# A change to a kernel

A Trainium2 kernel in raw Bass. Each change is traced through the code before it is run; then its result is given, and at the end why.

## The inputs

From the reference program:

~~~python
kernel_name = 'mk_audio_tower_d1_tok_audfeat256_r4_9af0e5'
~~~

The reference program's inputs, by name, type and shape:

~~~text
x: float32 [128, 125, 64]
L0_tok_w: float32 [5, 1, 64]
L0_tok_b: float32 [64]
L0_tok_gamma: float32 [64]
L0_tok_beta: float32 [64]
L0_tok_alpha: float32 [64]
L0_attn_A_log: float32 [16]
L0_attn_D_param: float32 [64]
L0_attn_scale: float32 [64]
L0_attn_W_dt: float32 [64, 64]
L0_attn_b_dt: float32 [64]
L0_attn_W_B: float32 [16, 64]
L0_attn_b_B: float32 [16]
L0_attn_W_C: float32 [16, 64]
L0_attn_b_C: float32 [16]
L0_ffn_Wr: float32 [64, 64]
L0_ffn_br: float32 [64]
L0_ffn_W1: float32 [64, 64, 128]
L0_ffn_b1: float32 [64, 128]
L0_ffn_W2: float32 [64, 128, 64]
L0_ffn_b2: float32 [64, 64]
~~~

## The kernel

This version passes the check below. Parts that the changes do not touch are left out, as marked.

~~~python
from contextlib import ExitStack
import concourse.bass as bass
from concourse import mybir
F32 = mybir.dt.float32
I32 = mybir.dt.int32
U32 = mybir.dt.uint32
ALU = mybir.AluOpType
ACT = mybir.ActivationFunctionType
AX_X = mybir.AxisListType.X
P = 128
T_IN = 125
C = 64
TAPS = 5
L = 63
GL = 7
NG = L // GL
CHUNKS = 3
GPC = NG // CHUNKS
CL = GL * GPC
N = 16
S = L + 1
DC = 16
NDC = C // DC
U = DC * S
BANK = 512
E = 64
# ... lines 27 to 29 left out
ROW = 68
TILES = PAIRS // P + E - 1
TPG = 3
GROUPS = TILES // TPG
NOWHERE = 99999.0
EPS_GN = 0.001
EPS_LN = 1e-05
# ... lines 37 to 47 stand in the diff
    return k + 1 - dve_upto(k)
class Chain:
    def __init__(self, eng, sem, at=0):
        self.eng, self.sem, self.at = eng, sem, at
    def link(self, ins):
        ins.then_inc(self.sem, 1)
        self.at = self.at + 1
        self.eng.wait_ge(self.sem, self.at)
def build(nc, x, w, b, gamma, beta, alpha, A_log, D_param, scale, W_dt, b_dt, W_B, b_B, W_C, b_C,
          Wr, br, W1, b1, W2, b2, out):
    sorted_rows = nc.dram_tensor("sorted_rows", (TILES * P, ROW), F32, kind="Internal").ap()
    expert_out = nc.dram_tensor("expert_out", (PAIRS, C), F32, kind="Internal").ap()
    with ExitStack() as ctx:
        def sb(name, shape, dt=F32):
            return ctx.enter_context(nc.sbuf_tensor(name, shape, dt))
        def sem(name):
            return ctx.enter_context(nc.semaphore(name))
        XPAIRS = L + 2
        x_w1 = sb("x_w1", [P, XPAIRS * P])
        hg = sb("hg", [P, L, C])
        xp1 = sb("xp1", [P, L, ROW])
        dt_xp2 = sb("dt_xp2", [P, L * ROW])
        xt = sb("xt", [P, XPAIRS * P])
        us_lg = sb("us_lg", [P, C * S])
        bc = sb("bc", [P, 2 * N, S])
        w2s = sb("w2s", [P, E * C])
        w_ring = sb("w_ring", [P, 4, U])
        hh_ring = sb("hh_ring", [P, 5, U])
        ident = sb("ident", [P, P])
# ... lines 77 to 84 left out
        vecs = sb("vecs", [P, 6, C])
        a_log = sb("a_log", [P, N])
        a_exp = sb("a_exp", [P, 4, N])
        eps = sb("eps", [P, 3])
        stats = sb("stats", [P, NG, 6])
        gn = sb("gn", [P, 4])
        ln_s = sb("ln_s", [P, 4, CL])
        pad_rows = sb("pad_rows", [P, TPG, ROW])
        mx = sb("mx", [P, L, 8])
        mi = sb("mi", [P, L, 8], U32)
        top = sb("top", [P, 7, L])
        iota_e = sb("iota_e", [P, E])
        iota_e_i = sb("iota_e_i", [P, E], I32)
        small = sb("small", [P, 10, E])
        small_i = sb("small_i", [P, E], I32)
        slot_i = sb("slot_i", [P, 2, L], I32)
        tile_no_i = sb("tile_no_i", [P, 2], I32)
        tile_no = sb("tile_no", [P, 2])
        tile_e = sb("tile_e", [P, 2])
        te = sb("te", [1, 2 * P], I32)
        out_idx = sb("out_idx", [P, 2, TPG], I32)
        uT = xt[0:C + 1, 0:3 * GL * P].rearrange("p (k n) -> p k n", k=3)
        dt = dt_xp2[:, 0:C * S]
        xp2 = dt_xp2[:, :].rearrange("p (l r) -> p l r", r=ROW)
        tmp = xt[:, 0:C * S]
# ... lines 110 to 127 stand in the diff
        o += 2 * TPG * P
        y_e = us_lg[:, o:o + 2 * TPG * C].rearrange("p (k t d) -> p k t d", k=2, d=C)
        o += 2 * TPG * C
        w1_e = us_lg[0:C + 1, o:o + 2 * TPG * HID].rearrange("p (k t n) -> p k t n", k=2, n=HID)
        y1 = xt[:, 0:L * C].rearrange("p (l d) -> p l d", d=C)
        y2 = xt[:, L * C:2 * L * C].rearrange("p (l d) -> p l d", d=C)
        ps = ctx.enter_context(nc.psum_tensor("ps", [P, 8, BANK], F32))
        def banks(a, n):
            return ps[:, a:a + n, :].rearrange("p k n -> p (k n)")
        s_x = [sem(f"s_x{g}") for g in range(NG)]
# ... lines 138 to 148 left out
        s_consts = sem("s_consts")
# ... lines 150 to 156 left out
        s_dve = sem("s_dve")
        s_act = sem("s_act")
        s_gnvar = sem("s_gnvar")
        s_gnsd = sem("s_gnsd")
        s_cen = sem("s_cen")
        s_sq = sem("s_sq")
        s_var = sem("s_var")
        s_sd = sem("s_sd")
        s_ln = sem("s_ln")
        s_uT = sem("s_uT")
        s_uTc = sem("s_uTc")
        s_proj = sem("s_proj")
        s_projc = sem("s_projc")
        s_us = sem("s_us")
        s_aexp = sem("s_aexp")
        s_acols = sem("s_acols")
        s_bdiv = sem("s_bdiv")
        s_lnp = sem("s_lnp")
        s_dt = sem("s_dt")
        s_r0 = sem("s_r0")
        s_up = sem("s_up")
# ... lines 178 to 181 left out
        s_b = sem("s_b")
        s_h = sem("s_h")
        s_hcv = sem("s_hcv")
# ... lines 185 to 191 stand in the diff
        s_ediff = sem("s_ediff")
        s_eexp = sem("s_eexp")
        s_gate = sem("s_gate")
# ... lines 195 to 197 left out
        s_tot = sem("s_tot")
        s_te = sem("s_te")
        s_teT = sem("s_teT")
# ... lines 201 to 207 stand in the diff
        s_relu = sem("s_relu")
        s_yps = sem("s_yps")
        s_ye = sem("s_ye")
        s_idx = sem("s_idx")
        s_sc = [sem(f"s_sc{k}") for k in range(2)]
        s_yl = [sem(f"s_yl{k}") for k in range(CHUNKS)]
# ... lines 214 to 219 left out
        def settle(eng):
            eng.sem_inc(s_settled, 1)
        block = ctx.enter_context(nc.Block())
        @block.sync
        def _(sp):
# ... lines 225 to 236 left out
            for g in range(NG):
                sp.wait_ge(s_x[g], 16)
                sp.sem_inc(s_xready, 1)
            sp.wait_ge(s_pool, 7)
            sp.dma_start(sorted_rows.rearrange("(p k t) r -> p k (t r)", p=P, t=TPG),
                         pad_rows[:, :, :].rearrange("p t r -> p (t r)").unsqueeze(1).broadcast_to(
                             [P, GROUPS, TPG * ROW])).then_inc(s_padw, 16)
            sp.dma_start(w2s[:, :].rearrange("k (e d) -> k e d", e=E), W2.rearrange("e k d -> k e d")
                         ).then_inc(s_moew, 16)
            sp.dma_start(wr[0:C, :], Wr).then_inc(s_moew, 16)
            sp.dma_start(wr[C:C + 1, :], br.rearrange("(a e) -> a e", a=1)).then_inc(s_moew, 16)
            sp.wait_ge(s_xT, NG)
            sp.dma_start(w1s[0:C, :].rearrange("k (e h) -> k e h", e=E), W1.rearrange("e k h -> k e h")
                         ).then_inc(s_moew, 16)
            sp.dma_start(w1s[C:C + 1, :], b1.rearrange("(a e) h -> a (e h)", a=1)).then_inc(s_moew, 16)
# ... lines 252 to 264 stand in the diff
            for c in range(CHUNKS):
                for k, y in enumerate((y1, y2)):
                    sp.dma_start(y[:, c * CL:(c + 1) * CL, :], eo[k, :, c * CL:(c + 1) * CL, :]
                                 ).then_inc(s_yl[c], 16)
            for c in range(CHUNKS):
                sp.wait_ge(s_fin, c + 1)
                sp.dma_start(out[:, c * CL:(c + 1) * CL, :], hg[:, c * CL:(c + 1) * CL, :]
                             ).then_inc(s_out, 16)
            sp.wait_ge(s_out, 16 * CHUNKS)
        @block.gpsimd
        def _(pool):
# ... lines 276 to 290 left out
            pool.iota(iota_e_i[:, :], [[1, E]], base=0, channel_multiplier=0).then_inc(s_consts, 1)
            pool.iota(tile_no_i[:, :], [[P, 2]], base=0, channel_multiplier=1).then_inc(s_consts, 1)
            pool.iota(slot_i[:, 0, :], [[1, L]], base=0, channel_multiplier=L).then_inc(s_consts, 1)
            pool.iota(slot_i[:, 1, :], [[1, L]], base=TOK, channel_multiplier=L).then_inc(s_consts, 1)
            pool.memset(us3[:, :, 0:1], 0.0).then_inc(s_consts, 1)
            scale_b = vecs[:, 5, :].unsqueeze(2).broadcast_to([P, C, CL])
            pool.wait_ge(s_vecs, 16 * 6)
            for c in range(CHUNKS):
                pool.wait_ge(s_ln, c + 1)
                pool.tensor_tensor(us3[:, :, 1 + c * CL:1 + (c + 1) * CL],
                                   xp1[:, c * CL:(c + 1) * CL, 0:C].rearrange("p l d -> p d l"),
# ... lines 302 to 313 stand in the diff
                    elif not last:
# ... lines 315 to 331 stand in the diff
            make_w(0, 1)
            with pool.Fori(0, NDC - 1) as c:
                chunk(c, False)
            chunk(NDC - 1, True)
            pool.wait_ge(s_padw, 16)
# ... lines 337 to 344 stand in the diff
            def scatter(k):
                settle(pool)
                for t in range(TPG):
                    pool.indirect_dma_start(
                        out=expert_out, out_offset=bass.IndirectOffsetOnAxis(ap=out_idx[:, k, t:t + 1], axis=0),
                        in_=y_e[:, k, t, :], in_offset=None, bounds_check=PAIRS - 1, oob_is_err=False
                    ).then_inc(s_sc[k], 16)
            with pool.Fori(0, GROUPS // 2) as q:
                for k in range(2):
                    pool.wait_ge(s_idx, 2 * q + k + 1 + ROWS_CR)
                    pool.wait_ge(s_ye, 2 * q + k + 1 + ROWS_CR)
                    scatter(k)
            pool.wait_ge(s_idx, GROUPS + ROWS_CR)
            pool.wait_ge(s_ye, GROUPS + ROWS_CR)
            scatter(0)
        @block.tensor
        def _(pe):
            def x_transposes(g, k):
                pe.wait_ge(s_xready, g + 1)
                t = banks(2 * k, 2)
                for j in range(GL):
                    last = pe.transpose(t[:, j * P:(j + 1) * P],
                                        x_w1[:, (GL * g + 1 + j) * P:(GL * g + 2 + j) * P], ident[:, :])
                last.then_inc(s_xT, 1)
            def conv(g, k):
                o = ps[:, 6 + [0, 1, 0][k], :]
                for j in range(GL + 2):
                    lo, hi = max(j - 2, 0), min(j, GL - 1)
                    m = lo - (j - 2)
                    last = pe.matmul(o[:, lo * C:(hi + 1) * C], xt[:, (GL * g + j) * P:(GL * g + j + 1) * P],
                                     wconv[:, m:m + hi - lo + 1, :],
                                     start=(j == 0), stop=(j == GL + 1), skip_group_check=True)
                last.then_inc(s_conv, 1)
# ... lines 378 to 390 stand in the diff
                conv(g, k)
            pe.wait_ge(s_wproj, 16 * 6)
            pe.transpose(ps[0:C + 1, 0, 0:NPROJ], wst[:, :], ident[0:NPROJ, 0:NPROJ]).then_inc(s_wT, 1)
            pe.wait_ge(s_wcat, 1)
            pe.wait_ge(s_y, NG)
            def project(first, weights, width, done, copied):
                for c in range(CHUNKS):
                    pe.wait_ge(s_ln, first + c + 1)
                    if first + c > 0:
                        pe.wait_ge(s_uTc, GPC * (first + c))
                    for k in range(GPC):
                        t = banks(2 * k, 2)
                        for j in range(GL):
                            last = pe.transpose(t[0:C + 1, j * P:(j + 1) * P],
                                                xp1[:, (GPC * c + k) * GL + j, 0:C + 1], ident[:, :])
                        last.then_inc(s_uT, 1)
                    for k in range(GPC):
                        pe.wait_ge(s_uTc, GPC * (first + c) + k + 1)
                        if c + k > 0:
                            pe.wait_ge(copied, GPC * c + k)
                        t = banks(6, 2)
                        for j in range(GL):
                            last = pe.matmul(t[:, j * P:j * P + width], uT[:, k, j * P:(j + 1) * P], weights,
                                             start=True, stop=True)
                        last.then_inc(done, 1)
            project(0, wcat[:, :], NPROJ, s_proj, s_projc)
# ... lines 417 to 440 stand in the diff
            pe.wait_ge(s_cnt, 2)
            pe.matmul(ps[:, 0, 0:E], ones[:, :], small[:, 1, :], start=True, stop=True).then_inc(s_tot, 1)
            pe.matmul(ps[:, 1, 0:E], tri[:, :], small[:, 1, :], start=True, stop=True).then_inc(s_tot, 1)
            pe.wait_ge(s_te, 2)
            for j in range(2):
                last = pe.transpose(ps[0:1, 2, j * P:(j + 1) * P], tile_e[:, j:j + 1], ident[:, :])
            last.then_inc(s_teT, 1)
            pe.wait_ge(s_tei, 1)
            pe.wait_ge(s_b2, 16)
            def rows_T(g, slot, k, landed):
                pe.wait_ge(s_rows[slot], landed)
                pe.wait_ge(s_rTc, g + 1)
                for t in range(TPG):
# ... lines 454 to 467 stand in the diff
                    o = ps[:, 4 + k, t * C:(t + 1) * C]
                    pe.matmul(o, hT_e[:, k, t * P:(t + 1) * P], w2s[:, bass.ds(es[t] * C, C)],
                              start=True, stop=False)
# ... lines 471 to 487 stand in the diff
            act.dma_start(wcol[0:C, 1:2], w[2, 0, :].rearrange("(c a) -> c a", a=1)).then_inc(s_wcol, 16)
            act.dma_start(wcol[C:P, 2:3], w[1, 0, :].rearrange("(c a) -> c a", a=1)).then_inc(s_wcol, 16)
            act.dma_start(wcol[0:C, 2:3], w[0, 0, :].rearrange("(c a) -> c a", a=1)).then_inc(s_wcol, 16)
            for i, v in enumerate((b, gamma, beta, alpha, D_param, scale)):
# ... lines 492 to 495 left out
            with act.Fori(0, CHUNKS) as c:
                for k in range(GPC):
                    g = GPC * c + k
                    act.wait_ge(s_xT, g + 1)
                    settle(act)
                    act.activation(xt[:, bass.ds((GL * g + 1) * P, GL * P)], banks(2 * k, 2)[:, 0:GL * P],
                                   ACT.Copy).then_inc(s_xTc, 1)
            act.wait_ge(s_wT, 1)
            act.activation(wcat[:, :], ps[0:C + 1, 0, 0:NPROJ], ACT.Copy).then_inc(s_wcat, 1)
            act.wait_ge(s_gnvar, 1)
            act.activation(gn[:, 2:3], gn[:, 1:2], ACT.Sqrt, bias=eps[:, 0:1]).then_inc(s_gnsd, 1)
            def norm_chunk(n):
                act.wait_ge(s_cen, n + 1)
                act.activation(sq, cen, ACT.Square).then_inc(s_sq, 1)
# ... lines 510 to 544 stand in the diff
                    settle(act)
                    act.activation(banks(6, 2), d, ACT.Tanh, scale=a_exp[:, 2, k:k + 1]).then_inc(s_th, 1)
                    act.wait_ge(s_h, c * N + k - 1 + H_CR)
# ... lines 548 to 560 stand in the diff
                act.wait_ge(s_hid, g - 1 + HID_CR)
                settle(act)
                for t in range(TPG):
                    e = act.value_load(te[0:1, bass.ds(TPG * g + t, 1)], min_val=0, max_val=E - 1)
                    act.activation(w1_e[:, k, t, :], w1s[:, bass.ds(e * HID, HID)], ACT.Copy)
                act.wait_ge(s_rT, g + 1)
                act.activation(xT_e[:, k, :], ps[0:C + 1, k, 0:TPG * P], ACT.Copy).then_inc(s_rTc, 1)
            act.wait_ge(s_moew, 16 * 5)
            act.wait_ge(s_tei, 1)
# ... lines 570 to 574 left out
        def _(dve):
# ... lines 576 to 597 left out
            with dve.Fori(0, CHUNKS) as c:
                for k in range(GPC):
# ... lines 600 to 602 left out
                    dve.tensor_tensor(y, ps[:, 6 + [0, 1, 0][k], 0:GL * C].rearrange("p (l d) -> p l d", d=C),
                                      vecs[:, 0:1, :].broadcast_to([P, GL, C]), ALU.add).then_inc(s_y, 1)
                    dve.wait_ge(s_y, g + 1)
                    dve.bn_stats(stats[:, bass.ds(g, 1), :].rearrange("p a s -> p (a s)"),
                                 y.rearrange("p l d -> p (l d)")).then_inc(s_dve, 1)
            ch.at = 7 + NG
            dve.wait_ge(s_dve, ch.at)
# ... lines 610 to 658 stand in the diff
            dve.tensor_scalar(a_exp[:, 2, :], a_exp[:, 0, :], -0.5, None, ALU.mult).then_inc(s_acols, 1)
            dve.reciprocal(a_exp[:, 3, :], a_exp[:, 0, :]).then_inc(s_acols, 1)
            dve.wait_ge(s_acols, 4)
# ... lines 662 to 682 stand in the diff
                    wv = w_ring[:, k % 4, :]
                    dA = banks(2 + 2 * (k % 2), 2)
                    dve.wait_ge(s_w, i + 1)
                    dve.wait_ge(s_th, i + 1)
                    dve.tensor_tensor(wv, banks(6, 2), wv, ALU.mult).then_inc(s_g, 1)
# ... lines 688 to 695 left out
                    dve.wait_ge(s_b, i + 1)
                    dve.tensor_tensor_scan(hh_ring[:, k % 2, :], dA, wv, 0.0, ALU.mult, ALU.add
# ... lines 698 to 741 stand in the diff
            dve.tensor_copy(cnt[:, 0:1], upto[:, 0:1]).then_inc(s_cnt, 1)
            dve.tensor_tensor(cnt[:, 1:E], upto[:, 1:E], upto[:, 0:E - 1], ALU.subtract).then_inc(s_cnt, 1)
            dve.wait_ge(s_tot, 2)
            tiles, ends, before, base, zero = (small[:, i, :] for i in (3, 4, 5, 6, 9))
            dve.memset(zero, 0.0).then_inc(s_dve, 1)
# ... lines 747 to 752 left out
            for j in range(2):
                ch.link(dve.tensor_scalar(small[:, 7 + j, :], ends, tile_no[:, j:j + 1], None, ALU.is_le))
                dve.tensor_reduce(tile_e[:, j:j + 1], small[:, 7 + j, :], AX_X, ALU.add).then_inc(s_te, 1)
            ch.link(dve.tensor_tensor(before, ends, tiles, ALU.subtract))
            ch.link(dve.scalar_tensor_tensor(out=before, in0=before, scalar=float(P), in1=ps[:, 1, 0:E],
                                             op0=ALU.mult, op1=ALU.add))
            dve.tensor_scalar(base[:, 0:1], before[:, 0:1], -1.0, None, ALU.add).then_inc(s_dve, 1)
# ... lines 760 to 766 stand in the diff
            ch.at = ch.at + 3
            dve.wait_ge(s_eexp, 1)
            ch.link(dve.tensor_scalar(top[:, 4, :], top[:, 1, :], 1.0, None, ALU.add))
            ch.link(dve.reciprocal(top[:, 5, :], top[:, 4, :]))
            dve.tensor_copy(xp1[:, :, C + 2:C + 3], top[:, 5, :].unsqueeze(2)).then_inc(s_gate, 1)
# ... lines 772 to 806 stand in the diff
                ch.link(dve.tensor_tensor(h, h, y1[:, c * CL:(c + 1) * CL, :], ALU.add))
                dve.tensor_tensor(h, h, y2[:, c * CL:(c + 1) * CL, :], ALU.add).then_inc(s_fin, 1)
# ... lines 809 to 827 left out
~~~

## The check

Each version is built for the chip and then run in the instruction-level simulator with its race detector on. The run must end, and the outputs must be finite and agree with the reference within bounds. A version can fail by a data race, a semaphore race, a deadlock, NaN or inf, wrong values, a read of memory that it has not written, or a refusal by the build. The simulator fills memory that was never written with NaN and refuses most reads of bytes that still belong to an earlier tile.

## Change 1, to the kernel above

~~~diff
--- before.py
+++ after.py
@@ -37,11 +37,12 @@
 DT_MIN = 1e-19
 DT_RESTART = 1e18
 NPROJ = C + 2 * N
-DVE_HC = (3, 7, 11, 15)
+DVE_HC = (2, 5, 8, 10, 13, 15)
 NV = len(DVE_HC)
 NPL = N - NV
 H_CR, HCV_CR, HCP_CR, ADD_CR, G_CR, H2_CR = 4, 1, 1, 2, 1, 1
-ROWS_CR, HID_CR, RTC_CR, YPS_CR = 3, 2, 2, 2
+RING = 6
+ROWS_CR, HID_CR, RTC_CR, YPS_CR = RING, 2, 2, 2
 def dve_upto(k):
     return sum(j in DVE_HC for j in range(k + 1)) - sum(j + N in DVE_HC for j in range(k + 1, 0))
 def pool_upto(k):
@@ -110,18 +111,20 @@
         up = xt[:, C * S:2 * C * S]
         us3 = us_lg[:, :].rearrange("p (d s) -> p d s", s=S)
         logits = us_lg[:, 0:L * E].rearrange("p (l e) -> p l e", e=E)
-        mask1 = xt[:, 0:E * L].rearrange("p (e l) -> p e l", l=L)
+        hh_flat = hh_ring[:, :, :].rearrange("p k n -> p (k n)")
+        gtmp = hh_flat[:, 0:CL * C].rearrange("p (l d) -> p l d", d=C)
+        mask1 = hh_flat[:, 0:E * L].rearrange("p (e l) -> p e l", l=L)
         mask2 = xt[:, C * S:C * S + E * L].rearrange("p (e l) -> p e l", l=L)
         w_flat = w_ring[:, :, :].rearrange("p k n -> p (k n)")
         b2s = w_flat[0:1, 0:E * C]
         cen = w_flat[:, 0:CL * C].rearrange("p (l d) -> p l d", d=C)
         sq = w_flat[:, CL * C:2 * CL * C].rearrange("p (l d) -> p l d", d=C)
-        rank = hh_ring[:, :, :].rearrange("p k n -> p (k n)")[:, 0:E * L]
+        rank = xt[:, 0:E * L]
         rank3 = rank.rearrange("p (e l) -> p e l", l=L)
         w1s = x_w1[0:C + 1, 0:E * HID]
         o = 0
-        rows_in = us_lg[:, 0:3 * TPG * ROW].rearrange("p (k t r) -> p k t r", k=3, r=ROW)
-        o += 3 * TPG * ROW
+        rows_in = us_lg[:, 0:RING * TPG * ROW].rearrange("p (k t r) -> p k t r", k=RING, r=ROW)
+        o += RING * TPG * ROW
         xT_e = us_lg[0:C + 1, o:o + 2 * TPG * P].rearrange("p (k n) -> p k n", k=2)
         o += 2 * TPG * P
         hT_e = us_lg[:, o:o + 2 * TPG * P].rearrange("p (k n) -> p k n", k=2)
@@ -185,7 +188,6 @@
         s_hcp = sem("s_hcp")
         s_skip = sem("s_skip")
         s_add = sem("s_add")
-        s_acc = sem("s_acc")
         s_h2 = sem("s_h2")
         s_lg = sem("s_lg")
         s_lgc = sem("s_lgc")
@@ -201,7 +203,7 @@
         s_tei = sem("s_tei")
         s_slot = sem("s_slot")
         s_disp = sem("s_disp")
-        s_rows = [sem(f"s_rows{k}") for k in range(3)]
+        s_rows = [sem(f"s_rows{k}") for k in range(RING)]
         s_rT = sem("s_rT")
         s_rTc = sem("s_rTc")
         s_hid = sem("s_hid")
@@ -252,13 +254,16 @@
             sp.wait_ge(s_ln, 2 * CHUNKS)
             sp.dma_start(b2s, b2.rearrange("(a e) d -> a (e d)", a=1)).then_inc(s_b2, 16)
             sp.wait_ge(s_disp, 16 * 2 * L)
-            with sp.Fori(0, GROUPS // 3) as q:
-                for k in range(3):
-                    sp.wait_ge(s_idx, 3 * q + k + 1)
-                    sp.wait_ge(s_ye, 3 * q + k + 1)
-                    sp.dma_start(rows_in[:, k],
-                                 sorted_rows[bass.ds((3 * q + k) * (TPG * P), TPG * P), :].rearrange(
-                                     "(t p) r -> p t r", t=TPG)).then_inc(s_rows[k], 16)
+            def load_rows(g, k):
+                sp.wait_ge(s_idx, g + 1)
+                sp.wait_ge(s_ye, g + 1)
+                sp.dma_start(rows_in[:, k], sorted_rows[bass.ds(g * (TPG * P), TPG * P), :].rearrange(
+                    "(t p) r -> p t r", t=TPG)).then_inc(s_rows[k], 16)
+            with sp.Fori(0, GROUPS // RING) as q:
+                for k in range(RING):
+                    load_rows(RING * q + k, k)
+            for k in range(GROUPS % RING):
+                load_rows(GROUPS - GROUPS % RING + k, k)
             for k in range(2):
                 sp.wait_ge(s_sc[k], 16 * TPG * ((GROUPS + 1 - k) // 2))
             eo = expert_out.rearrange("(k b l) d -> k b l d", k=2, l=L)
@@ -302,12 +307,20 @@
                                    scale_b, ALU.mult).then_inc(s_us, 1)
             up3 = up.rearrange("p (d s) -> p d s", s=S)
             def make_w(c, k):
+                if k == 0:
+                    pool.wait_ge(s_up, c + 1)
                 pool.wait_ge(s_h, c * N + k + 1)
                 settle(pool)
                 pool.tensor_tensor(w_ring[:, k % 4, :].rearrange("p (d s) -> p d s", s=S),
                                    up3[:, bass.ds(c * DC, DC), :],
                                    bc[:, k:k + 1, :].broadcast_to([P, DC, S]), ALU.mult).then_inc(s_w, 1)
             def chunk(c, last):
+                pool.wait_ge(s_add, c * (N + 1) + ADD_CR)
+                settle(pool)
+                pool.tensor_tensor(hh_ring[:, 4, :].rearrange("p (d s) -> p d s", s=S),
+                                   us3[:, bass.ds(c * DC, DC), :],
+                                   vecs[:, 4, bass.ds(c * DC, DC)].unsqueeze(2).broadcast_to([P, DC, S]),
+                                   ALU.mult).then_inc(s_skip, 1)
                 for k in range(N):
                     if k + 2 < N:
                         make_w(c, k + 2)
@@ -315,17 +328,10 @@
                         make_w(c + 1, k + 2 - N)
                     if k not in DVE_HC:
                         pool.wait_ge(s_h, c * N + k + 1 + H_CR)
-                        pool.wait_ge(s_add, c * (N + 1) + k - 1 + ADD_CR)
+                        pool.wait_ge(s_add, c * (N + 1) + k + ADD_CR)
                         pool.tensor_tensor(hc_buf(k), h_buf(k),
                                            bc[:, N + k:N + k + 1, :].broadcast_to([P, DC, S]),
                                            ALU.mult).then_inc(s_hcp, 1)
-                pool.wait_ge(s_add, c * (N + 1) + ADD_CR)
-                settle(pool)
-                pool.tensor_tensor(hh_ring[:, 4, :].rearrange("p (d s) -> p d s", s=S),
-                                   us3[:, bass.ds(c * DC, DC), :],
-                                   vecs[:, 4, bass.ds(c * DC, DC)].unsqueeze(2).broadcast_to([P, DC, S]),
-                                   ALU.mult).then_inc(s_skip, 1)
-            pool.wait_ge(s_up, NDC)
             pool.wait_ge(s_bdiv, 1)
             pool.wait_ge(s_us, CHUNKS)
             make_w(0, 0)
@@ -337,8 +343,9 @@
             pool.wait_ge(s_gate, 2)
             pool.wait_ge(s_xp2, 1)
             for k, rows in enumerate((xp1, xp2)):
-                pool.wait_ge(s_slot, k + 1)
                 for l in range(L):
+                    if l % CL == 0:
+                        pool.wait_ge(s_slot, CHUNKS * k + l // CL + 1)
                     pool.indirect_dma_start(
                         out=sorted_rows, out_offset=bass.IndirectOffsetOnAxis(ap=slot_i[:, k, l:l + 1], axis=0),
                         in_=rows[:, l, :], in_offset=None).then_inc(s_disp, 16)
@@ -378,13 +385,14 @@
             pe.wait_ge(s_ident, 1)
             pe.wait_ge(s_zero, 4)
             x_transposes(0, 0)
+            x_transposes(1, 1)
             pe.wait_ge(s_wconv, 3)
             for g in range(NG):
                 k = g % GPC
-                if g < NG - 1:
+                if g < NG - 2:
                     if g > 0:
                         pe.wait_ge(s_xTc, g)
-                    x_transposes(g + 1, (k + 1) % 3)
+                    x_transposes(g + 2, (k + 2) % 3)
                 pe.wait_ge(s_xTc, min(g + 2, NG))
                 if g > 0:
                     pe.wait_ge(s_y, g)
@@ -417,24 +425,24 @@
             pe.wait_ge(s_projc, NG)
             with pe.Fori(0, NDC) as c:
                 pe.wait_ge(s_h2, c + H2_CR)
-                for k in range(N + 1):
-                    if k == N:
+                half = DC // 2
+                for k in range(-1, N):
+                    if k < 0:
                         pe.wait_ge(s_skip, c + 1)
                     elif k in DVE_HC:
                         pe.wait_ge(s_hcv, c * NV + dve_upto(k) + HCV_CR)
                     else:
                         pe.wait_ge(s_hcp, c * NPL + pool_upto(k) + HCP_CR)
-                    buf = 4 if k == N else 2 + k % 2
+                    buf = 4 if k < 0 else 2 + k % 2
                     for i in range(2):
                         last = pe.matmul(ps[:, i, :], ident[:, :], hh_ring[:, buf, i * BANK:(i + 1) * BANK],
-                                         start=(k == 0), stop=False, skip_group_check=True)
+                                         start=(k < 0), stop=(k == N - 1), skip_group_check=True)
                     last.then_inc(s_add, 1)
-                half = DC // 2
-                for i in range(2):
-                    last = pe.matmul(ps[:, i, :].rearrange("p (d s) -> p d s", s=S)[:, :, 1:S], ident[:, :],
-                                     hg[:, :, bass.ds(c * DC + i * half, half)].rearrange("p l d -> p d l"),
-                                     start=False, stop=True, skip_group_check=True)
-                last.then_inc(s_acc, 1)
+                    if k < 0:
+                        for i in range(2):
+                            pe.matmul(ps[:, i, :].rearrange("p (d s) -> p d s", s=S)[:, :, 1:S], ident[:, :],
+                                      hg[:, :, bass.ds(c * DC + i * half, half)].rearrange("p l d -> p d l"),
+                                      start=False, stop=False, skip_group_check=True)
             pe.wait_ge(s_moew, 16 * 5)
             pe.wait_ge(s_h2, NDC + H2_CR)
             project(CHUNKS, wr[:, :], E, s_lg, s_lgc)
@@ -454,14 +462,15 @@
                     last = pe.transpose(ps[0:C + 1, k, t * P:(t + 1) * P], rows_in[:, slot, t, 0:C + 1],
                                         ident[:, :])
                 last.then_inc(s_rT, 1)
-            def experts(g, k):
-                es = [pe.value_load(te[0:1, bass.ds(TPG * g + t, 1)], min_val=0, max_val=E - 1)
-                      for t in range(TPG)]
+            def hidden(g, k):
                 pe.wait_ge(s_rTc, g + 1 + RTC_CR)
                 for t in range(TPG):
                     last = pe.matmul(ps[:, 2 + k, t * P:(t + 1) * P], w1_e[:, k, t, :],
                                      xT_e[:, k, t * P:(t + 1) * P], start=True, stop=True)
                 last.then_inc(s_hid, 1)
+            def outputs(g, k):
+                es = [pe.value_load(te[0:1, bass.ds(TPG * g + t, 1)], min_val=0, max_val=E - 1)
+                      for t in range(TPG)]
                 pe.wait_ge(s_relu, g + 1)
                 pe.wait_ge(s_ye, g - 1 + ROWS_CR)
                 for t in range(TPG):
@@ -471,17 +480,20 @@
                     last = pe.matmul(o, ones[0:1, :], b2s[:, bass.ds(es[t] * C, C)], start=False, stop=True)
                 last.then_inc(s_yps, 1)
             rows_T(0, 0, 0, 16)
-            with pe.Fori(0, (GROUPS - 3) // 6) as q:
-                for k in range(6):
-                    g = 6 * q + k
-                    rows_T(g + 1, (k + 1) % 3, (k + 1) % 2, 16 * (2 * q + (k + 1) // 3 + 1))
-                    experts(g, k % 2)
-            q = (GROUPS - 3) // 6
-            for k in range(3):
-                g = GROUPS - 3 + k
-                if k < 2:
-                    rows_T(g + 1, (k + 1) % 3, (k + 1) % 2, 16 * (2 * q + 1))
-                experts(g, k % 2)
+            rows_T(1, 1, 1, 16)
+            hidden(0, 0)
+            with pe.Fori(0, GROUPS // RING) as q:
+                for k in range(RING):
+                    g = RING * q + k
+                    rows_T(g + 2, (k + 2) % RING, k % 2, 16 * (q + (k + 2) // RING + 1))
+                    hidden(g + 1, (k + 1) % 2)
+                    outputs(g, k % 2)
+            for g in range(GROUPS - GROUPS % RING, GROUPS):
+                if g + 2 < GROUPS:
+                    rows_T(g + 2, (g + 2) % RING, g % 2, 16 * ((g + 2) // RING + 1))
+                if g + 1 < GROUPS:
+                    hidden(g + 1, (g + 1) % 2)
+                outputs(g, g % 2)
         @block.scalar
         def _(act):
             act.dma_start(wcol[C:P, 1:2], w[3, 0, :].rearrange("(c a) -> c a", a=1)).then_inc(s_wcol, 16)
@@ -510,35 +522,39 @@
                 act.wait_ge(s_var, n + 1)
                 act.activation(ln_s[:, 2, :], ln_s[:, 1, :], ACT.Sqrt, scale=1.0 / C, bias=eps[:, 1:2]
                                ).then_inc(s_sd, 1)
-            def norm_loop(first):
-                with act.Fori(0, CHUNKS) as c:
-                    norm_chunk(first + c)
-                    for k in range(GPC):
-                        g = GPC * (first + c) + k
-                        act.wait_ge(s_uT, g + 1)
-                        act.activation(uT[:, k, :], banks(2 * k, 2)[0:C + 1, 0:GL * P], ACT.Copy
-                                       ).then_inc(s_uTc, 1)
-            norm_loop(0)
+            def norms(first):
+                for c in range(CHUNKS + 1):
+                    if c < CHUNKS:
+                        norm_chunk(first + c)
+                    if c > 0:
+                        for k in range(GPC):
+                            act.wait_ge(s_uT, GPC * (first + c - 1) + k + 1)
+                            act.activation(uT[:, k, :], banks(2 * k, 2)[0:C + 1, 0:GL * P], ACT.Copy
+                                           ).then_inc(s_uTc, 1)
+            norms(0)
             act.wait_ge(s_aexp, 16)
             act.activation(a_exp[:, 0, :], a_log[:, :], ACT.Exp).then_inc(s_acols, 1)
             act.wait_ge(s_projc, NG)
-            with act.Fori(0, NDC) as c:
-                ch = Chain(act, s_act, c * 3)
-                t = tmp[:, bass.ds(c * U, U)]
-                d = dt[:, bass.ds(c * U, U)]
+            ch = Chain(act, s_act)
+            for c in range(NDC + 1):
+                if c < NDC:
+                    t, d = tmp[:, c * U:(c + 1) * U], dt[:, c * U:(c + 1) * U]
+                    ch.link(act.activation(t, d, ACT.Abs))
+                    ch.link(act.activation(t, t, ACT.Exp, scale=-1.0))
+                    act.activation(t, t, ACT.Ln, bias=eps[:, 2:3]).then_inc(s_lnp, 1)
+                if c > 0:
+                    t, d, r = (v[:, (c - 1) * U:c * U] for v in (tmp, dt, up))
+                    act.wait_ge(s_dt, c)
+                    ch.link(act.activation(t, d, ACT.Ln))
+                    act.activation(r, t, ACT.Exp, scale=-1.0).then_inc(s_r0, 1)
+            act.wait_ge(s_acols, 4)
+            def sum_out(c):
+                act.wait_ge(s_add, (c + 1) * (N + 1) + ADD_CR)
                 settle(act)
-                ch.link(act.activation(t, d, ACT.Abs))
-                settle(act)
-                ch.link(act.activation(t, t, ACT.Exp, scale=-1.0))
-                settle(act)
-                act.activation(t, t, ACT.Ln, bias=eps[:, 2:3]).then_inc(s_lnp, 1)
-                act.wait_ge(s_dt, c + 1)
-                settle(act)
-                ch.link(act.activation(t, d, ACT.Ln))
-                settle(act)
-                act.activation(up[:, bass.ds(c * U, U)], t, ACT.Exp, scale=-1.0).then_inc(s_r0, 1)
-            act.wait_ge(s_acols, 4)
-            with act.Fori(0, NDC) as c:
+                act.activation(hg[:, :, bass.ds(c * DC, DC)].rearrange("p l d -> p d l"),
+                               banks(0, 2).rearrange("p (d s) -> p d s", s=S)[:, :, 1:S], ACT.Copy
+                               ).then_inc(s_h2, 1)
+            def exps(c, behind):
                 for k in range(N):
                     d = dt[:, bass.ds(c * U, U)]
                     act.wait_ge(s_g, c * N + k + G_CR)
@@ -548,13 +564,14 @@
                     settle(act)
                     act.activation(banks(2 + 2 * (k % 2), 2), d, ACT.Exp, scale=a_exp[:, 1, k:k + 1]
                                    ).then_inc(s_dA, 1)
-                act.wait_ge(s_acc, c + 1)
-                settle(act)
-                act.activation(hg[:, :, bass.ds(c * DC, DC)].rearrange("p l d -> p d l"),
-                               banks(0, 2).rearrange("p (d s) -> p d s", s=S)[:, :, 1:S], ACT.Copy
-                               ).then_inc(s_h2, 1)
-            norm_loop(CHUNKS)
-            act.wait_ge(s_ediff, 1)
+                    if k == 2 and behind:
+                        sum_out(c - 1)
+            exps(0, False)
+            with act.Fori(1, NDC) as c:
+                exps(c, True)
+            sum_out(NDC - 1)
+            norms(CHUNKS)
+            act.wait_ge(s_ediff, CHUNKS)
             act.activation(top[:, 1, :], top[:, 0, :], ACT.Exp).then_inc(s_eexp, 1)
             act.activation(xp2[:, :, 0:C + 1], xp1[:, :, 0:C + 1], ACT.Copy).then_inc(s_xp2, 1)
             def rT_copy(g, k):
@@ -610,49 +627,52 @@
             dve.bn_aggr(gn[:, 0:2], stats[:, :, :].rearrange("p g s -> p (g s)")).then_inc(s_gnvar, 1)
             dve.wait_ge(s_gnsd, 1)
             ch.link(dve.reciprocal(gn[:, 3:4], gn[:, 2:3]))
-            start = ch.at
             def b_of(i):
                 return vecs[:, i:i + 1, :].broadcast_to([P, CL, C])
-            def norm_chunk(n, c):
-                h = hg[:, bass.ds(CL * c, CL), :]
-                settle(dve)
+            def group_norm(c):
+                h = hg[:, CL * c:CL * (c + 1), :]
+                ch.link(dve.scalar_tensor_tensor(out=h, in0=h, scalar=gn[:, 0:1], in1=b_of(1),
+                                                 op0=ALU.subtract, op1=ALU.mult))
+                ch.link(dve.scalar_tensor_tensor(out=h, in0=h, scalar=gn[:, 3:4], in1=b_of(2),
+                                                 op0=ALU.mult, op1=ALU.add))
+                ch.link(dve.scalar_tensor_tensor(out=gtmp, in0=h, scalar=0.0, in1=b_of(3),
+                                                 op0=ALU.min, op1=ALU.mult))
+                ch.link(dve.scalar_tensor_tensor(out=h, in0=h, scalar=0.0, in1=gtmp,
+                                                 op0=ALU.max, op1=ALU.add))
+            def centre(c):
+                h = hg[:, CL * c:CL * (c + 1), :]
                 ch.link(dve.tensor_reduce(ln_s[:, 0, :], h, AX_X, ALU.add))
                 ch.link(dve.tensor_scalar(ln_s[:, 3, :], ln_s[:, 0, :], 1.0 / C, None, ALU.mult))
                 dve.tensor_tensor(cen, h, ln_s[:, 3, :].unsqueeze(2).broadcast_to([P, CL, C]), ALU.subtract
                                   ).then_inc(s_cen, 1)
+            def normalise(n, c):
                 dve.wait_ge(s_sq, n + 1)
                 dve.tensor_reduce(ln_s[:, 1, :], sq, AX_X, ALU.add).then_inc(s_var, 1)
                 dve.wait_ge(s_sd, n + 1)
                 ch.link(dve.reciprocal(ln_s[:, 0, :], ln_s[:, 2, :]))
                 dve.wait_ge(s_cen, n + 1)
-                dve.tensor_tensor(xp1[:, bass.ds(CL * c, CL), 0:C], cen,
+                dve.tensor_tensor(xp1[:, CL * c:CL * (c + 1), 0:C], cen,
                                   ln_s[:, 0, :].unsqueeze(2).broadcast_to([P, CL, C]), ALU.mult
                                   ).then_inc(s_ln, 1)
                 dve.wait_ge(s_ln, n + 1)
-            def proj_copy(g, k):
-                dve.wait_ge(s_proj, g + 1)
-                t = banks(6, 2)[:, 0:GL * P].rearrange("p (l n) -> p l n", n=P)
-                dve.tensor_copy(dt.rearrange("p (d s) -> p d s", s=S)[:, :, bass.ds(1 + GL * g, GL)],
-                                t[:, :, 0:C].rearrange("p l n -> p n l")).then_inc(s_dve, 1)
-                dve.tensor_copy(bc[:, :, bass.ds(1 + GL * g, GL)],
-                                t[:, :, C:NPROJ].rearrange("p l n -> p n l")).then_inc(s_projc, 1)
-                ch.at = ch.at + 1
-            GN_LN = 4 + 3
-            with dve.Fori(0, CHUNKS) as c:
-                ch.at = start + c * (GN_LN + GPC)
-                h = hg[:, bass.ds(CL * c, CL), :]
-                ch.link(dve.scalar_tensor_tensor(out=h, in0=h, scalar=gn[:, 0:1], in1=b_of(1),
-                                                 op0=ALU.subtract, op1=ALU.mult))
-                ch.link(dve.scalar_tensor_tensor(out=h, in0=h, scalar=gn[:, 3:4], in1=b_of(2),
-                                                 op0=ALU.mult, op1=ALU.add))
-                ch.link(dve.scalar_tensor_tensor(out=cen, in0=h, scalar=0.0, in1=b_of(3),
-                                                 op0=ALU.min, op1=ALU.mult))
-                ch.link(dve.scalar_tensor_tensor(out=h, in0=h, scalar=0.0, in1=cen,
-                                                 op0=ALU.max, op1=ALU.add))
-                norm_chunk(c, c)
-                for k in range(GPC):
-                    proj_copy(GPC * c + k, k)
-            ch.at = start + CHUNKS * (GN_LN + GPC)
+            def proj_copies(c):
+                for g in range(GPC * c, GPC * (c + 1)):
+                    dve.wait_ge(s_proj, g + 1)
+                    t = banks(6, 2)[:, 0:GL * P].rearrange("p (l n) -> p l n", n=P)
+                    dve.tensor_copy(dt.rearrange("p (d s) -> p d s", s=S)[:, :, 1 + GL * g:1 + GL * (g + 1)],
+                                    t[:, :, 0:C].rearrange("p l n -> p n l")).then_inc(s_dve, 1)
+                    dve.tensor_copy(bc[:, :, 1 + GL * g:1 + GL * (g + 1)],
+                                    t[:, :, C:NPROJ].rearrange("p l n -> p n l")).then_inc(s_projc, 1)
+                    ch.at = ch.at + 1
+            group_norm(0)
+            for c in range(CHUNKS):
+                centre(c)
+                if c + 1 < CHUNKS:
+                    group_norm(c + 1)
+                normalise(c, c)
+                if c > 0:
+                    proj_copies(c - 1)
+            proj_copies(CHUNKS - 1)
             dve.wait_ge(s_projc, NG)
             dve.wait_ge(s_acols, 1)
             dve.tensor_scalar(a_exp[:, 1, :], a_exp[:, 0, :], -1.0, None, ALU.mult).then_inc(s_acols, 1)
@@ -662,21 +682,20 @@
             dve.tensor_tensor(bc[:, 0:N, :], bc[:, 0:N, :], a_exp[:, 3, :].unsqueeze(2).broadcast_to([P, N, S]),
                               ALU.mult).then_inc(s_bdiv, 1)
             dve.wait_ge(s_us, CHUNKS)
-            start = ch.at
-            with dve.Fori(0, NDC) as c:
-                ch.at = start + c * 3
-                t = tmp[:, bass.ds(c * U, U)]
-                d = dt[:, bass.ds(c * U, U)]
-                r = up[:, bass.ds(c * U, U)]
-                dve.wait_ge(s_lnp, c + 1)
-                ch.link(dve.scalar_tensor_tensor(out=d, in0=d, scalar=0.0, in1=t, op0=ALU.max, op1=ALU.add))
-                dve.tensor_scalar(d, d, DT_MIN, None, ALU.max).then_inc(s_dt, 1)
-                dve.wait_ge(s_r0, c + 1)
-                dve.wait_ge(s_dt, c + 1)
-                ch.link(dve.tensor_tensor(t, d, r, ALU.mult))
-                ch.link(dve.scalar_tensor_tensor(out=t, in0=t, scalar=-2.0, in1=r, op0=ALU.add, op1=ALU.mult))
-                dve.tensor_tensor(r, t, us_lg[:, bass.ds(c * U, U)], ALU.mult).then_inc(s_up, 1)
-            ch.at = start + NDC * 3
+            for c in range(NDC + 1):
+                if c < NDC:
+                    t, d = tmp[:, c * U:(c + 1) * U], dt[:, c * U:(c + 1) * U]
+                    dve.wait_ge(s_lnp, c + 1)
+                    ch.link(dve.scalar_tensor_tensor(out=d, in0=d, scalar=0.0, in1=t, op0=ALU.max, op1=ALU.add))
+                    dve.tensor_scalar(d, d, DT_MIN, None, ALU.max).then_inc(s_dt, 1)
+                if c > 0:
+                    t, d, r, u = (v[:, (c - 1) * U:c * U] for v in (tmp, dt, up, us_lg))
+                    dve.wait_ge(s_r0, c)
+                    dve.wait_ge(s_dt, c)
+                    ch.link(dve.tensor_tensor(t, d, r, ALU.mult))
+                    ch.link(dve.scalar_tensor_tensor(out=t, in0=t, scalar=-2.0, in1=r, op0=ALU.add,
+                                                     op1=ALU.mult))
+                    dve.tensor_tensor(r, t, u, ALU.mult).then_inc(s_up, 1)
             with dve.Fori(0, NDC) as c:
                 for k in range(N):
                     i = c * N + k
@@ -698,44 +717,49 @@
                                            ).then_inc(s_h, 1)
                     if k in DVE_HC:
                         dve.wait_ge(s_h, i + 1 + H_CR)
-                        dve.wait_ge(s_add, c * (N + 1) + k - 1 + ADD_CR)
+                        dve.wait_ge(s_add, c * (N + 1) + k + ADD_CR)
                         dve.tensor_tensor(hc_buf(k), h_buf(k),
                                           bc[:, N + k:N + k + 1, :].broadcast_to([P, DC, S]), ALU.mult
                                           ).then_inc(s_hcv, 1)
             dve.wait_ge(s_h2, NDC + H2_CR)
-            start = ch.at
-            with dve.Fori(0, CHUNKS) as c:
-                ch.at = start + c * 3
-                norm_chunk(c + CHUNKS, c)
-                for k in range(GPC):
-                    g = GPC * c + k
+            dve.wait_ge(s_consts, 5)
+            dve.tensor_copy(iota_e[:, :], iota_e_i[:, :]).then_inc(s_dve, 1)
+            dve.tensor_copy(tile_no[:, :], tile_no_i[:, :]).then_inc(s_dve, 1)
+            ch.at = ch.at + 2
+            def choose(c):
+                ls = range(CL * c, CL * (c + 1))
+                span = slice(CL * c, CL * (c + 1))
+                for g in range(GPC * c, GPC * (c + 1)):
                     dve.wait_ge(s_lg, g + 1)
                     t = banks(6, 2)[:, 0:GL * P].rearrange("p (l n) -> p l n", n=P)
-                    dve.tensor_copy(logits[:, bass.ds(GL * g, GL), :], t[:, :, 0:E]).then_inc(s_lgc, 1)
-            ch.at = start + CHUNKS * 3
-            dve.wait_ge(s_lgc, NG)
-            for l in range(L):
-                dve.max(mx[:, l, :], logits[:, l, :]).then_inc(s_dve, 1)
-            ch.at = ch.at + L
+                    dve.tensor_copy(logits[:, GL * g:GL * (g + 1), :], t[:, :, 0:E]).then_inc(s_lgc, 1)
+                dve.wait_ge(s_lgc, GPC * (c + 1))
+                for l in ls:
+                    dve.max(mx[:, l, :], logits[:, l, :]).then_inc(s_dve, 1)
+                ch.at = ch.at + CL
+                dve.wait_ge(s_dve, ch.at)
+                for l in ls:
+                    dve.max_index(mi[:, l, :], mx[:, l, :], logits[:, l, :]).then_inc(s_dve, 1)
+                ch.at = ch.at + CL
+                dve.tensor_tensor(top[:, 0, span], mx[:, span, 1], mx[:, span, 0], ALU.subtract
+                                  ).then_inc(s_ediff, 1)
+                dve.wait_ge(s_dve, ch.at)
+                dve.tensor_copy(top[:, 2, span], mi[:, span, 0]).then_inc(s_dve, 1)
+                ch.at = ch.at + 1
+                ch.link(dve.tensor_copy(top[:, 3, span], mi[:, span, 1]))
+                ie = iota_e[:, :].unsqueeze(2).broadcast_to([P, E, CL])
+                for j, m in ((2, mask1), (3, mask2)):
+                    dve.tensor_tensor(m[:, :, span], ie, top[:, j:j + 1, span].broadcast_to([P, E, CL]),
+                                      ALU.is_equal).then_inc(s_dve, 1)
+                ch.at = ch.at + 2
+            for c in range(CHUNKS):
+                centre(c)
+                if c > 0:
+                    choose(c - 1)
+                normalise(CHUNKS + c, c)
+            choose(CHUNKS - 1)
             dve.wait_ge(s_dve, ch.at)
-            for l in range(L):
-                dve.max_index(mi[:, l, :], mx[:, l, :], logits[:, l, :]).then_inc(s_dve, 1)
-            ch.at = ch.at + L
-            dve.tensor_tensor(top[:, 0, :], mx[:, :, 1], mx[:, :, 0], ALU.subtract).then_inc(s_ediff, 1)
-            dve.wait_ge(s_consts, 5)
-            dve.wait_ge(s_dve, ch.at)
-            dve.tensor_copy(iota_e[:, :], iota_e_i[:, :]).then_inc(s_dve, 1)
-            dve.tensor_copy(tile_no[:, :], tile_no_i[:, :]).then_inc(s_dve, 1)
-            dve.tensor_copy(top[:, 2, :], mi[:, :, 0]).then_inc(s_dve, 1)
-            ch.at = ch.at + 3
-            ch.link(dve.tensor_copy(top[:, 3, :], mi[:, :, 1]))
-            ie = iota_e[:, :].unsqueeze(2).broadcast_to([P, E, L])
-            for j, m in ((2, mask1), (3, mask2)):
-                dve.tensor_tensor(m, ie, top[:, j:j + 1, :].broadcast_to([P, E, L]), ALU.is_equal
-                                  ).then_inc(s_dve, 1)
-            ch.at = ch.at + 2
-            dve.wait_ge(s_dve, ch.at)
-            ch.link(dve.tensor_tensor_scan(rank, xt[:, 0:E * L], xt[:, C * S:C * S + E * L], 0.0,
+            ch.link(dve.tensor_tensor_scan(rank, hh_flat[:, 0:E * L], xt[:, C * S:C * S + E * L], 0.0,
                                            ALU.add, ALU.add))
             upto, cnt = small[:, 0, :], small[:, 1, :]
             ch.link(dve.tensor_copy(upto, rank3[:, :, L - 1]))
@@ -760,7 +784,6 @@
             ch.at = ch.at + 1
             ch.link(dve.scalar_tensor_tensor(out=base[:, 1:E], in0=before[:, 1:E], scalar=-1.0,
                                              in1=upto[:, 0:E - 1], op0=ALU.add, op1=ALU.subtract))
-            ch.link(dve.tensor_tensor(rank3, rank3, base.unsqueeze(2).broadcast_to([P, E, L]), ALU.add))
             dve.tensor_copy(xp1[:, :, C + 1:C + 2], slot_i[:, 0, :].unsqueeze(2)).then_inc(s_dve, 1)
             dve.tensor_copy(xp2[:, :, C + 1:C + 2], slot_i[:, 1, :].unsqueeze(2)).then_inc(s_dve, 1)
             dve.memset(xp2[:, :, C + 3:C + 4], 0.0).then_inc(s_dve, 1)
@@ -772,35 +795,44 @@
             dve.tensor_tensor(xp2[:, :, C + 2:C + 3], top[:, 1, :].unsqueeze(2), top[:, 5, :].unsqueeze(2),
                               ALU.mult).then_inc(s_gate, 1)
             for k, m in enumerate((mask1, mask2)):
-                ch.link(dve.tensor_tensor(m, m, rank3, ALU.mult))
-                ch.link(dve.tensor_reduce(top[:, 6, :], m.rearrange("p e l -> p l e"), AX_X, ALU.add))
-                dve.tensor_copy(slot_i[:, k, :], top[:, 6, :]).then_inc(s_slot, 1)
-                if k == 0:
-                    dve.wait_ge(s_slot, 1)
-                    dve.wait_ge(s_teT, 1)
-                    dve.tensor_scalar(te[:, :], ps[0:1, 2, 0:2 * P], float(E - 1), None, ALU.min
-                                      ).then_inc(s_tei, 1)
-            def group(g, k, slot, landed, q2):
+                for c in range(CHUNKS):
+                    span = slice(CL * c, CL * (c + 1))
+                    if k == 0:
+                        ch.link(dve.tensor_tensor(rank3[:, :, span], rank3[:, :, span],
+                                                  base.unsqueeze(2).broadcast_to([P, E, CL]), ALU.add))
+                    ch.link(dve.tensor_tensor(m[:, :, span], m[:, :, span], rank3[:, :, span], ALU.mult))
+                    ch.link(dve.tensor_reduce(top[:, 6, span], m[:, :, span].rearrange("p e l -> p l e"), AX_X,
+                                              ALU.add))
+                    dve.tensor_copy(slot_i[:, k, span], top[:, 6, span]).then_inc(s_slot, 1)
+                dve.wait_ge(s_slot, CHUNKS * (k + 1))
+            dve.wait_ge(s_teT, 1)
+            dve.tensor_scalar(te[:, :], ps[0:1, 2, 0:2 * P], float(E - 1), None, ALU.min).then_inc(s_tei, 1)
+            def relu(g, k):
                 dve.wait_ge(s_hid, g + 1 + HID_CR)
                 dve.wait_ge(s_yps, g - 1 + YPS_CR)
                 dve.tensor_scalar(hT_e[:, k, :], ps[:, 2 + k, 0:TPG * P], 0.0, None, ALU.max
                                   ).then_inc(s_relu, 1)
+            def gated(g, k, slot, landed, scattered):
                 dve.wait_ge(s_rows[slot], landed)
-                if q2 is not None:
-                    dve.wait_ge(s_sc[k], 16 * TPG * q2)
+                if scattered is not None:
+                    dve.wait_ge(s_sc[k], 16 * TPG * scattered)
                 dve.tensor_copy(out_idx[:, k, :], rows_in[:, slot, :, C + 1]).then_inc(s_idx, 1)
                 dve.wait_ge(s_yps, g + 1 + YPS_CR)
                 dve.tensor_tensor(y_e[:, k], ps[:, 4 + k, 0:TPG * C].rearrange("p (t d) -> p t d", d=C),
                                   rows_in[:, slot, :, C + 2:C + 3].broadcast_to([P, TPG, C]), ALU.mult
                                   ).then_inc(s_ye, 1)
-            for g in range(6):
-                group(g, g % 2, g % 3, 16 * (g // 3 + 1), g // 2 or None)
-            with dve.Fori(1, (GROUPS - 3) // 6) as q:
-                for k in range(6):
-                    group(6 * q + k, k % 2, k % 3, 16 * (2 * q + k // 3 + 1), 3 * q + k // 2)
-            for k in range(3):
-                g = GROUPS - 3 + k
-                group(g, k % 2, k, 16 * (g // 3 + 1), g // 2)
+            relu(0, 0)
+            for g in range(RING):
+                relu(g + 1, (g + 1) % 2)
+                gated(g, g % 2, g, 16, g // 2 or None)
+            with dve.Fori(1, GROUPS // RING) as q:
+                for k in range(RING):
+                    relu(RING * q + k + 1, (k + 1) % 2)
+                    gated(RING * q + k, k % 2, k, 16 * (q + 1), RING // 2 * q + k // 2)
+            for g in range(GROUPS - GROUPS % RING, GROUPS):
+                if g + 1 < GROUPS:
+                    relu(g + 1, (g + 1) % 2)
+                gated(g, g % 2, g % RING, 16 * (g // RING + 1), g // 2)
             for c in range(CHUNKS):
                 h = hg[:, c * CL:(c + 1) * CL, :]
                 dve.wait_ge(s_yl[c], 32)
~~~

### Trace

1. Hunks in order.
 - Constants: `DVE_HC` grows to six entries, so NV=6 and NPL=10; RING=6; ROWS_CR=6.
 - Views: `gtmp` and `mask1` go in `hh_ring`, `rank` in `xt`, `rows_in` takes 6 slots of `us_lg`.
 - Semaphores: `s_acc` removed; `s_rows` becomes six.
 - sync: `load_rows` over 6 slots plus a tail of 3.
 - gpsimd: `make_w` waits `s_up` per chunk, the skip product moves to the head of `chunk`, `s_add` waits shift by one; dispatch waits `s_slot` per third.
 - tensor: transposes run two groups ahead (banks 0-5); the scan sum starts with skip in banks 0-1; experts split into `hidden` and `outputs`.
 - scalar: `norms`, softplus and `sum_out` are software-pipelined.
 - vector: `group_norm`, `centre`, `normalise`, `proj_copies`, `choose`, `relu`, `gated`.

2. Ring space and counts. `rows_in` takes 6*3*68=1224 floats, `xT_e` 768, `hT_e` 768, `y_e` 384, which is 3144; `w1_e` adds 6*HID. With HID=128 (`hT_e` fills 128 partitions) the end is 3912, below C*S=4096. TOK=128*63, so PAIRS//P=126, TILES=189, GROUPS=63: ten trips of 6, tail groups 60 to 62. Load g waits `s_idx` and `s_ye` at g+1 with 6 credits, so group g-6 has finished. PE trip q=9, k=5 transposes group 61 from slot 1 at 16*(9+1+1)=176, matching ten loop loads and one tail load. Closed.

3. Expert pipeline. Can `hidden(g+1)` overwrite a bank still being read? Bank 2+(g+1)%2 was read by `relu(g-1)`; `outputs(g-1)` had already waited `s_relu` at g on PE. `relu(g+1)` needs `s_yps` at g+2, less 2 credits: outputs 0 to g-1 done, so `hT_e` is free. PE issues `hidden(g+1)` before `outputs(g)`, and DVE `relu(g+1)` before `gated(g)`, so neither waits on the other's later item. Scatter counts are 3q+k//2 per parity. This part closes.

4. First transposes. At g the PE writes set (g+2)%3, last used by group g-1, under `pe.wait_ge(s_xTc, g)`. At g=0 set 2 is fresh; at g=6 group 8 goes to set 2, whose group 5 copy is covered by `s_xTc` 6. Conv banks 6 and 7 still have `s_y`. No collision.

5. First layer norm. DVE order: `group_norm(0)`, `centre(0)`, `group_norm(1)`, `normalise(0,0)`, `centre(1)`, `group_norm(2)`, `normalise(1,1)`, `proj_copies(0)`, `centre(2)`, and so on. ACT order: `norm_chunk(0)`, `norm_chunk(1)`, three uT copies, `norm_chunk(2)`, copies. ACT's `norm_chunk(1)` waits `s_var` at 2, which `normalise(1,1)` gives before DVE reaches `proj_copies(0)`. ACT then makes the copies, PE projects, DVE proceeds. `gtmp` is apart from `cen`, which ACT is reading. Live.

6. Softplus. ACT writes t for chunk c, then for c-1 waits `s_dt` at c before overwriting its t; DVE's first op on that t is linked before the `s_dt` increment. DVE rewrites t only after `s_r0`. At c=1 DVE needs `s_lnp` 2, which ACT issues before waiting `s_dt` 1. Pool's `make_w(c,0)` waits `s_up` c+1, covering the only `up` slice it reads. Closed.

7. Scan sum. Each chunk gives 17 `s_add` increments, skip first. A product into buffer 2+k%2 needs skip and 0..k-2 added: 1+(k-1)=k, which is `c*(N+1)+k+ADD_CR`. Does ACT's late `sum_out(c-1)` block? PE chunk c waits for it; ACT reaches it after the k=2 Exp, which needs only mult k=1 and scan k=0. Scan k=2 needs the k=0 product, whose `s_add` wait asks only for the previous chunk. `make_w(c,2)` comes before that product. The previous chunk's last product, k=15, is DVE's and precedes chunk c. No cycle there. The final add carries the increment that `sum_out` waits on; the Trainium skill has matmuls completing in program order, so the `hg` matmuls precede it.

8. Buffers after the scan. `mask1` lies in `hh_ring`, whose last readers precede `s_add` and hence the `s_h2` DVE waits for. `mask2` starts at float 4096 of `xt`, past uT's 2688. `rank` overwrites uT's floats only after all `s_lg`. Closed.

9. Second layer norm. The DVE loop is
`centre(c)`, then `if c > 0: choose(c - 1)`, then `normalise(CHUNKS + c, c)`.
Unlike step 5, the consumer of the projection comes before `normalise`. Written out: `centre(0)`, `normalise(3,0)`, `centre(1)`, `choose(0)`, `normalise(4,1)`, ...
ACT's `norms(CHUNKS)`: `norm_chunk(3)`; then at c=1 `norm_chunk(4)` followed by copies for groups 9 to 11.
Counts after `normalise(3,0)`: `s_cen` 4, `s_sq` 4, `s_var` 4, `s_sd` 4, `s_ln` 4. After `centre(1)`: `s_cen` 5.
Does `choose(0)` depend on something ACT holds back? It begins with `dve.wait_ge(s_lg, g + 1)` at g=0, so `s_lg` must reach 1.

10. Following that wait. `s_lg` is incremented only by `project(CHUNKS, wr[:, :], E, s_lg, s_lgc)`. At c=0 PE passes `s_ln` 4 and `s_uTc` 9, transposes, raises `s_uT` to 12, then stops at `pe.wait_ge(s_uTc, GPC * (first + c) + k + 1)` = 10. The tenth `s_uTc` comes from ACT's copy, after `norm_chunk(4)`.
`norm_chunk(4)` passes `s_cen` 5, squares, raises `s_sq` to 5, and then waits `act.wait_ge(s_var, n + 1)` = 5. `s_var` stands at 4; its only increment is in `normalise`, the fifth in `normalise(4,1)`. DVE reaches that only after `choose(0)`.
So: DVE waits `s_lg` 1 for PE, PE waits `s_uTc` 10 for ACT, ACT waits `s_var` 5 for DVE. Could a credit break it? The first-pass counts just satisfied, 3 for `s_var` and 9 for `s_uTc`, are those of credit-free semaphores: a spare `s_var` in the first pass would have let ACT run Sqrt on an unwritten `ln_s` row. The cycle is closed by printed lines, on every schedule.

11. Remaining places. The dispatch waits `s_slot` at CHUNKS*k + l//CL + 1, matching six increments; `s_ediff` gets three, matching `act.wait_ge(s_ediff, CHUNKS)`. Neither is reached.

12. Weighing. Everything up to the second norm holds in the printed lines. The three-engine cycle of step 10 is certain and independent of timing, and no earlier race or bad value was found. Forecast: the run stops in a deadlock between vector, tensor and scalar engines at `choose(0)`.

Verdict before the run: it deadlocks (chance of passing: 3 in 100).

### Result

The version deadlocked.

~~~text
DeadlockException: Deadlock detected!
simulate(): machine quiescent with 57 timeline(s) still parked — deadlock:
  core 0 I-1409: parked on SemWait { wait: SyncWait { sync_type: semaphore, id: 138, ant_name: Some("s_uTc"), wait_mode: sem_ge_imm, wait_value: Some(10), wait_reg: None }, receive_overhead_ns: 29 }
  core 0 I-2708: parked on SemWait { wait: SyncWait { sync_type: semaphore, id: 134, ant_name: Some("s_var"), wait_mode: sem_ge_imm, wait_value: Some(5), wait_reg: None }, receive_overhead_ns: 8 }
[cut]
~~~

## Trying a fix

Step 10 found it: I-1409, parked on s_uTc 10, is the tensor engine's wait in project; I-2708, parked on s_var 5, is norm_chunk(4)'s. The message is cut before any s_lg line. Normalise must precede choose(c - 1), matching proj_copies in the first pass.

~~~diff
--- before.py
+++ after.py
@@ -755,7 +755,7 @@
             for c in range(CHUNKS):
                 centre(c)
+                normalise(CHUNKS + c, c)
                 if c > 0:
                     choose(c - 1)
-                normalise(CHUNKS + c, c)
             choose(CHUNKS - 1)
             dve.wait_ge(s_dve, ch.at)
~~~

Now normalise(4, 1) gives s_var 5 before choose(0), so the scalar engine reaches the copies for groups 9 to 11 and s_lg can rise; normalise(5, 2) does this for choose(1). The chain counts stay consistent, and normalise ends on s_ln before the next centre reuses cen and ln_s. The remaining risk is a fault in the slot or expert code, which the deadlock kept from running; its printed counts appear to close. Chance of passing: 86 in 100.

The patched version passed the check.

The pass confirms that the reordered vector loop removes the deadlock and that the later code closes; the patched version was not run on a chip. The patch cures the fault. It gives up `choose(c - 1)` as vector work during ACT's Square of the next chunk. "Normalise must precede choose(c - 1)" is too strong: by the printed waits, moving ACT's `s_var` wait and Sqrt behind the uT copies would also break the cycle.

## Why change 1 failed

The rule comes from the code: each engine's stream stops at an unmet wait, so a ring of such waits never opens. Before the change vector finished `norm_chunk` before waiting for logits, and ACT finished its own before copying. The Trainium skill, "Debugging Trainium Hangs", names unsatisfiable semaphore waits as a cause of hangs, so a chip would hang too (not run).

The trace in hindsight. The forecast was right. Steps 9 and 10 decided it, by noticing that `choose(c - 1)` stands before `normalise`, unlike `proj_copies(c - 1)` in step 5, and following the waits through all three engines. Step 2 inferred HID, PAIRS and TOK, whose definitions are in left-out lines, and step 7's "Scan k=2 needs the k=0 product" rests on a left-out wait. Step 10 inferred that `s_var` and `s_uTc` carry no credit; the parked values settle that doubt. The closures of steps 2 to 8 and the counts of step 11 fit the patched version, which passed and leaves those lines alone.

To carry over. When several engines' loops are software-pipelined together, write out each engine's order over the trips of every pass, the first, second and last included, and check that no wait in one engine needs, directly or through other engines, work that stands behind a wait for something the first engine does only later.
